# A change to a kernel

A Trainium2 kernel in Tile. Each change is traced through the code before it is run; then its result is given, and at the end why.

## The inputs

From the reference program:

~~~python
kernel_name = 'mk_conv_preact_d2_conv_nchw512_8a238e'
~~~

The reference program's inputs, by name, type and shape:

~~~text
x: float32 [8, 512, 32, 32]
L0_conv_cv1_w: float32 [512, 512, 1, 1]
L0_conv_cv1_bn: float32 [4, 512]
L0_conv_cv2_w: float32 [512, 1024, 1, 1]
L0_conv_cv2_bn: float32 [4, 512]
L0_conv_m_cv1_w: float32 [2, 256, 256, 3, 3]
L0_conv_m_cv1_bn: float32 [2, 4, 256]
L0_conv_m_qkv_w: float32 [2, 768, 256, 1, 1]
L0_conv_m_rw: float32 [2, 1, 4, 64, 1, 32]
L0_conv_m_rh: float32 [2, 1, 4, 64, 32, 1]
L0_conv_m_cv2_w: float32 [2, 256, 256, 1, 1]
L0_conv_m_cv2_bn: float32 [2, 4, 256]
L1_conv_conv: float32 [512, 512, 1, 1]
L1_conv_S: float32 [512, 16]
L1_conv_T: float32 [512, 16]
~~~

## The kernel

This version passes the check below. Lines that stand in the diff are not repeated here, as marked.

~~~python
from contextlib import ExitStack
import concourse.bass as bass
import concourse.tile as tile
from concourse import mybir
from concourse.bass import ts
from concourse.masks import make_identity
from concourse._compat import with_exitstack
F32 = mybir.dt.float32
AF = mybir.ActivationFunctionType
ALU = mybir.AluOpType
AX = mybir.AxisListType
PSUM = bass.MemoryType.PSUM
P = 128
NB = 8
CT = 4
IT = 2
F = 32
HW = F * F
HALF = 512
# ... lines 20 to 83 stand in the diff
    nc.gpsimd.memset(ones, 1.0)
    mhalf = const.tile([P, BN_ALL], F32, name="mhalf")
    nc.gpsimd.memset(mhalf, -0.5)
    gmat = const.tile([P, P], F32, name="gmat")
    nc.gpsimd.memset(gmat, 1.0 / 16.0)
# ... lines 89 to 118 stand in the diff
            nc.vector.tensor_copy(self.gm, ps[:, :CT])
            self.d = small.tile([P, CT], F32, tag="gd", name=f"gd_{self.name}")
            nc.vector.tensor_tensor(self.d, self.mv[:, :, 0], self.gm, ALU.subtract)
            nc.vector.tensor_tensor(self.d, self.d, self.d, ALU.mult)
            nc.vector.tensor_tensor(self.d, self.d, self.mv[:, :, 1], ALU.add)
        def var(self):
            ps = bank(f"gv_{self.name}")
            nc.tensor.matmul(ps[:, :CT], gmat, self.d, start=True, stop=True)
            v = small.tile([P, CT], F32, tag="gv", name=f"gvs_{self.name}")
            nc.vector.tensor_scalar_add(v, ps[:, :CT], 1e-5)
# ... lines 129 to 322 stand in the diff
        nc.vector.tensor_copy(gi, gi_i)
        full = [P, 2 * CT, NG]
        sc = s_sb.rearrange("p a k g -> p (a k) g")
        cols = small.tile([P, 4, 2 * CT], F32, tag="cols", bufs=1, name="cols")
        top, rsum, gain, idx = (cols[:, j] for j in range(4))
        def wide(v):
            return v.unsqueeze(2).to_broadcast(full)
        e, oh, lower = scr[:, 1], scr[:, 2], scr[:, 3]
        nc.vector.tensor_reduce(top, sc, AX.X, ALU.max)
        nc.vector.tensor_tensor(e, sc, wide(top), ALU.subtract)
        nc.scalar.activation(e, e, AF.Exp)
        nc.vector.tensor_reduce(rsum, e, AX.X, ALU.add)
        nc.vector.reciprocal(rsum, rsum)
        nc.vector.tensor_tensor(e, e, wide(rsum), ALU.mult)
        nc.vector.tensor_reduce(gain, e, AX.X, ALU.max)
        nc.vector.tensor_tensor(oh, e, wide(gain), ALU.is_equal)
        nc.vector.tensor_tensor(oh, oh, gi, ALU.mult)
# ... lines 340 to 346 stand in the diff
                nc.tensor.transpose(ps[:NG, ts(k, P)], oh[:, CT * a + k], ident)
            nc.vector.tensor_copy(oht[:, a], ps[:NG])
# ... lines 349 to 355 stand in the diff
        )
        rank = small.tile([P, CT], F32, tag="rank", bufs=1, name="rank")
        for k in range(CT):
            ps = bank(f"rank_{k}")
            terms = [(ones, lower[:, CT + c]) for c in range(CT)] + [(ones, oh[:, CT + c]) for c in range(k)]
            terms.append((tri, oh[:, CT + k]))
            for n, (w, rhs) in enumerate(terms):
# ... lines 363 to 422 stand in the diff
    from concourse.bass_utils import run_bass_kernel_spmd
    a = {k: np.asarray(v) for k, v in inputs.items()}
    def tiled(w):
        w = w.reshape(*w.shape[:-2], -1, P, w.shape[-1])
# ... lines 427 to 440 stand in the diff
        "rw": a["L0_conv_m_rw"].reshape(NBLK, IT, P, F).transpose(2, 0, 1, 3),
        "rh": a["L0_conv_m_rh"].reshape(NBLK, IT, P, F).transpose(2, 0, 1, 3),
        "conv": tiled(a["L1_conv_conv"][:, :, 0, 0]),
        "s": tiled(a["L1_conv_S"]),
        "t": tiled(a["L1_conv_T"]),
    }
    nc = bacc.Bacc("TRN2", target_bir_lowering=False, num_devices=1)
    given, args = {}, []
    for name, v in arrays.items():
# ... lines 450 to 457 stand in the diff
~~~

## The check

Each version is built for the chip and then run in the instruction-level simulator with its race detector on. The run must end, and the outputs must be finite and agree with the reference within bounds. A version can fail by a data race, a semaphore race, a deadlock, NaN or inf, wrong values, a read of memory that it has not written, or a refusal by the build. The simulator fills memory that was never written with NaN and refuses most reads of bytes that still belong to an earlier tile. Tile gives a tile its slot at its first write; tiles of one tag take their slots in the order in which the code first writes them, while other ready work may be reordered; a deadlock over slots is found when the kernel is built.

## Change 1, to the kernel above

~~~diff
--- before.py
+++ after.py
@@ -20,64 +20,54 @@
 NBLK = 2
 HD = 64
 NG = 16
-QB = 256
-KP = 4
+KT = 8
+NGR = 17
 BN_CV1, BN_CV2, BN_M1, BN_M2, BN_ALL = 0, 4, 8, 12, 16
 @with_exitstack
 def conv_preact_kernel(ctx: ExitStack, tc: tile.TileContext, x, cv1, cv2, mcv1, qkv, mcv2, bn, rw, rh, conv, s_in, t_in, out):
     nc = tc.nc
-    const = ctx.enter_context(tc.tile_pool(name="const", bufs=1))
-    big = ctx.enter_context(tc.tile_pool(name="big", bufs=6))
-    mid = ctx.enter_context(tc.tile_pool(name="mid", bufs=2))
-    stp = ctx.enter_context(tc.tile_pool(name="stp", bufs=9))
-    wst = ctx.enter_context(tc.tile_pool(name="wst", bufs=2))
-    xpool = ctx.enter_context(tc.tile_pool(name="xpool", bufs=8))
-    small = ctx.enter_context(tc.tile_pool(name="small", bufs=2))
-    ps_a = ctx.enter_context(tc.tile_pool(name="ps_a", bufs=2, space=PSUM))
-    ps_t = ctx.enter_context(tc.tile_pool(name="ps_t", bufs=2, space=PSUM))
-    ps_o = ctx.enter_context(tc.tile_pool(name="ps_o", bufs=2, space=PSUM))
-    def big_tile(name, shape=(P, 2, HW)):
-        return big.tile(list(shape), F32, tag="big", name=name)
-    def mid_tile(name, shape=(P, HW)):
-        return mid.tile(list(shape), F32, tag="mid", name=name)
-    def acc_tile(name):
-        return ps_a.tile([P, 2, HALF], F32, tag="acc", name=name)
+    stt = nc.vector.scalar_tensor_tensor
+    def pool(name, bufs, **kw):
+        return ctx.enter_context(tc.tile_pool(name=name, bufs=bufs, **kw))
+    const = pool("const", 1)
+    dram = pool("dram", 1, space=bass.MemoryType.DRAM)
+    small = pool("small", 2)
+    qkvp = pool("qkvp", 2)
+    stp = pool("stp", 9)
+    one = pool("one", 1)
+    wp = pool("wp", 4)
+    gx = pool("gx", 4)
+    gy = pool("gy", 4)
+    gr = pool("gr", 2)
+    tp = pool("tp", 3)
+    wt = pool("wt", 3)
+    ps_l = pool("ps_l", 1, space=PSUM)
+    ps_m = pool("ps_m", 1, space=PSUM)
+    ps_o = pool("ps_o", 1, space=PSUM)
+    ps_f = pool("ps_f", 3, space=PSUM)
+    def pair(p, tag, name):
+        return p.tile([P, 2, HALF], F32, tag=tag, name=name)
     def bank(name):
-        return ps_t.tile([P, HALF], F32, tag="bank", name=name)
-    def whole(ps):
-        return ps.rearrange("p h n -> p (h n)")
-    def rows(ap):
-        return ap.rearrange("p (r c) -> p r c", c=F)
-    def load_x(n):
-        tiles = []
-        for k in range(CT):
-            t = xpool.tile([P, HW], F32, tag="x", name=f"x_{n}_{k}")
-            nc.sync.dma_start(out=t, in_=x[n, ts(k, P), :])
-            tiles.append(t)
-        return tiles
-    xs = load_x(0)
+        return ps_f.tile([P, HALF], F32, tag="bank", name=name)
+    def half_tile(name):
+        return tp.tile([P, HALF], F32, tag="t", name=name)
+    def flat(t):
+        return t.rearrange("p a b -> p (a b)")
+    def load(dst, src):
+        nc.sync.dma_start(out=dst, in_=src)
+    def weights(name, shape, src):
+        t = wp.tile([P, *shape], F32, tag="w", name=name)
+        load(t, src)
+        return t
     bn_sb = const.tile([P, 4, BN_ALL], F32, name="bn_sb")
-    nc.scalar.dma_start(out=bn_sb, in_=bn)
-    w_cv1 = const.tile([P, CT, 512], F32, name="w_cv1")
-    nc.scalar.dma_start(out=w_cv1, in_=cv1)
     s_sb = const.tile([P, 2, CT, NG], F32, name="s_sb")
-    nc.scalar.dma_start(out=s_sb[:, 0], in_=s_in)
-    nc.scalar.dma_start(out=s_sb[:, 1], in_=t_in)
-    w_qkv = [const.tile([P, IT, 768], F32, name=f"w_qkv_{i}") for i in range(NBLK)]
-    w_m2 = [const.tile([P, IT, 256], F32, name=f"w_m2_{i}") for i in range(NBLK)]
     rw_sb = const.tile([P, NBLK, IT, F], F32, name="rw_sb")
     rh_sb = const.tile([P, NBLK, IT, F], F32, name="rh_sb")
-    def load_weights():
-        nc.scalar.dma_start(out=w_qkv[0], in_=qkv[0])
-        nc.scalar.dma_start(out=rw_sb, in_=rw)
-        nc.scalar.dma_start(out=rh_sb, in_=rh)
-        nc.scalar.dma_start(out=w_m2[0], in_=mcv2[0])
-        nc.sync.dma_start(out=w_qkv[1], in_=qkv[1])
-        nc.sync.dma_start(out=w_m2[1], in_=mcv2[1])
-    def stream(name, source, shape):
-        t = wst.tile([P, *shape], F32, tag="wst", name=name)
-        nc.sync.dma_start(out=t, in_=source)
-        return t
+    w_m1 = [[dram.tile([P, IT, IT, 3, P], F32, name=f"w_m1_{i}_{r}") for r in range(6)] for i in range(NBLK)]
+    w_l1 = [dram.tile([P, CT, 256], F32, name=f"w_l1_{c}") for c in range(2)]
+    r_dram = [dram.tile([P, IT, HW], F32, name=f"r_{i}") for i in range(NBLK)]
+    y_dram = [[dram.tile([P, IT, HW], F32, name=f"y_{n}_{j}") for j in range(4)] for n in range(NB)]
+    x2_dram = [dram.tile([P, 2, CT, HALF], F32, name=f"x2_{n}") for n in range(NB)]
     ident = const.tile([P, P], F32, name="ident")
     make_identity(nc, ident)
     ones = const.tile([P, P], F32, name="ones")
@@ -89,30 +79,28 @@
     g3 = gmat.rearrange("p (g e) -> p g e", e=16)
     nc.gpsimd.affine_select(out=g3, in_=g3, pattern=[[-16, 8], [0, 16]], compare_op=ALU.is_ge, fill=0.0, base=0, channel_multiplier=1)
     nc.gpsimd.affine_select(out=g3, in_=g3, pattern=[[16, 8], [0, 16]], compare_op=ALU.is_ge, fill=0.0, base=15, channel_multiplier=-1)
-    ypad = [const.tile([P, IT, F + 2, F + 2], F32, name=f"ypad{i}") for i in range(NBLK)]
-    for t in ypad:
-        nc.vector.memset(t, 0.0)
-    def inside(i, k):
-        return ypad[i][:, k, 1 : F + 1, 1 : F + 1]
+    ybuf = const.tile([P, IT, F + 4, F], F32, name="ybuf")
+    nc.vector.memset(ybuf, 0.0)
+    planes = [const.tile([P, NGR, F + 2], F32, name=f"plane{j}") for j in range(4)]
+    for t in planes:
+        nc.gpsimd.memset(t, 0.0)
+    plane_count = [0]
+    def y_rows(c, h):
+        return ybuf[:, c, 1 + 16 * h : 17 + 16 * h].rearrange("p r x -> p (r x)")
     bn_s = const.tile([P, BN_ALL], F32, name="bn_s")
     bn_b = const.tile([P, BN_ALL], F32, name="bn_b")
-    nc.vector.tensor_scalar_add(bn_b, bn_sb[:, 3], 1e-3)
-    nc.gpsimd.tensor_tensor(bn_s, bn_b, mhalf, ALU.pow)
-    nc.vector.tensor_tensor(bn_s, bn_s, bn_sb[:, 0], ALU.mult)
-    nc.vector.tensor_tensor(bn_b, bn_sb[:, 2], bn_s, ALU.mult)
-    nc.vector.tensor_tensor(bn_b, bn_sb[:, 1], bn_b, ALU.subtract)
     def bn_silu(dst, src, col):
         nc.scalar.activation(dst, src, AF.Silu, bias=bn_b[:, col : col + 1], scale=bn_s[:, col : col + 1])
     class GroupNorm:
-        def __init__(self, name, tiles):
-            self.name, self.tiles = name, tiles
-            self.mv = small.tile([P, CT, 2], F32, tag="mv", name=f"mv_{name}")
-        def stats(self, k):
-            st = small.tile([P, 2, 6], F32, tag="st", name=f"st_{self.name}_{k}")
-            for h in range(2):
-                nc.vector.bn_stats(st[:, h], self.tiles[k][:, ts(h, HALF)])
-            nc.vector.bn_aggr(self.mv[:, k], st.rearrange("p h s -> p (h s)"))
+        def __init__(self, name):
+            self.name = name
+            self.st = small.tile([P, CT, 2, 6], F32, tag="st", bufs=3, name=f"st_{name}")
+        def stats(self, k, h, src):
+            nc.vector.bn_stats(self.st[:, k, h], src)
         def mean(self):
+            self.mv = small.tile([P, CT, 2], F32, tag="mv", name=f"mv_{self.name}")
+            for k in range(CT):
+                nc.vector.bn_aggr(self.mv[:, k], self.st[:, k].rearrange("p h s -> p (h s)"))
             ps = bank(f"gm_{self.name}")
             nc.tensor.matmul(ps[:, :CT], gmat, self.mv[:, :, 0], start=True, stop=True)
             self.gm = small.tile([P, CT], F32, tag="gm", name=f"gms_{self.name}")
@@ -129,194 +117,319 @@
             self.rstd = small.tile([P, CT], F32, tag="gr", name=f"gr_{self.name}")
             nc.gpsimd.tensor_tensor(self.rstd, v, mhalf[:, :CT], ALU.pow)
             self.off = small.tile([P, CT], F32, tag="go", name=f"go_{self.name}")
-            nc.vector.scalar_tensor_tensor(self.off, self.gm, -1.0, self.rstd, ALU.mult, ALU.mult)
-        def apply(self):
-            xn = [big_tile(f"xn_{self.name}_{j}") for j in range(2)]
-            for k in range(CT):
-                nc.vector.tensor_scalar(
-                    xn[k // 2][:, k % 2], self.tiles[k], self.rstd[:, k : k + 1], self.off[:, k : k + 1], ALU.mult, ALU.add
+            stt(self.off, self.gm, -1.0, self.rstd, ALU.mult, ALU.mult)
+        def apply(self, k, dst, src):
+            nc.vector.tensor_scalar(dst, src, self.rstd[:, k : k + 1], self.off[:, k : k + 1], ALU.mult, ALU.add)
+    def accumulate(ps, terms):
+        for n, (w, moving) in enumerate(terms):
+            nc.tensor.matmul(ps, w, moving, start=(n == 0), stop=(n == len(terms) - 1))
+            if n % 2 and n < len(terms) - 1:
+                yield 1.72
+        yield 1.72 if len(terms) % 2 == 0 else 0.86
+    class Image:
+        def __init__(self, n):
+            self.n = n
+        def load_x(self):
+            n = self.n
+            self.gn0 = GroupNorm(f"a{n}")
+            self.xs = {}
+            for h in range(2):
+                for kp in range(2):
+                    t = pair(gx, "gx", f"x_{n}_{h}_{kp}")
+                    load(t, x[n, kp, :, :, ts(h, HALF)])
+                    for k in range(2):
+                        self.gn0.stats(2 * kp + k, h, t[:, k])
+                    self.xs[h, kp] = t
+        def norm_x(self):
+            self.gn0.mean()
+            self.gn0.var()
+            for (h, kp), t in self.xs.items():
+                for k in range(2):
+                    self.gn0.apply(2 * kp + k, t[:, k], t[:, k])
+        def conv1(self, cp):
+            n = self.n
+            w = weights(f"w_cv1_{n}_{cp}", (CT, 256), cv1[cp])
+            for h in range(2):
+                for co in range(IT):
+                    ps = bank(f"cv1_{n}_{cp}_{co}_{h}")
+                    yield from accumulate(ps, [(w[:, k, ts(co, P)], self.xs[h, k // 2][:, k % 2]) for k in range(CT)])
+                    dst = half_tile(f"y0_{n}_{co}_{h}") if cp == 0 else y_rows(co, h)
+                    bn_silu(dst, ps, BN_CV1 + IT * cp + co)
+                    load(y_dram[n][cp][:, co, ts(h, HALF)], dst)
+        def conv3(self, i):
+            n = self.n
+            name = f"{n}_{i}"
+            groups = ybuf.rearrange("p c r x -> p (c r x)").rearrange("p (g r x) -> p g r x", r=4, x=F)
+            d = [groups[:, 0:NGR, r] for r in range(4)] + [groups[:, 1 : NGR + 1, r] for r in range(2)]
+            def temp(nm):
+                return wt.tile([P, NGR, F], F32, tag="wt", name=f"{nm}_{name}")
+            def plane():
+                plane_count[0] += 1
+                return planes[plane_count[0] % 4]
+            def inner(u):
+                return u[:, :, 1 : F + 1]
+            def product(r, u):
+                w = weights(f"w_m1_{name}_{r}", (IT, IT, 3, P), w_m1[i][r])
+                ps = bank(f"m1_{name}_{r}")
+                terms = [(c, dx) for c in range(IT) for dx in range(3)]
+                for co in range(IT):
+                    for j, (c, dx) in enumerate(terms):
+                        nc.tensor.matmul(
+                            ps[:, ts(co, 256)].rearrange("p (t x) -> p t x", x=F),
+                            w[:, co, c, dx],
+                            u[:, 9 * c : 9 * c + 8, dx : dx + F],
+                            start=(j == 0),
+                            stop=(j == len(terms) - 1),
+                        )
+                        if j % 3 == 2 and (co, j) != (1, 5):
+                            yield 1.33
+                yield 1.33
+                self.ps = ps
+            z = self.z = qkvp.tile([P, IT, HW], F32, tag="z", bufs=1, name=f"z_{name}")
+            y4 = z.rearrange("p c (t j x) -> p (c t) j x", j=4, x=F)
+            y = [y4[:, :, j] for j in range(4)]
+            def tx(ap):
+                return ap.rearrange("p (g x) -> p g x", x=F)
+            mm, ss, dd = (pair(gx, "gx", f"{q}_{name}") for q in ("mm", "ss", "dd"))
+            a, b = temp("a"), temp("b")
+            stt(a, d[2], -4.0, d[4], ALU.mult, ALU.add)
+            stt(b, d[1], -4.0, d[3], ALU.mult, ALU.add)
+            u1, u2 = plane(), plane()
+            nc.vector.tensor_tensor(inner(u1), a, b, ALU.add)
+            nc.vector.tensor_tensor(inner(u2), a, b, ALU.subtract)
+            a, b = temp("a2"), temp("b2")
+            nc.vector.tensor_tensor(a, d[4], d[2], ALU.subtract)
+            nc.vector.tensor_tensor(b, d[3], d[1], ALU.subtract)
+            u3, u4 = plane(), plane()
+            stt(inner(u3), b, 2.0, a, ALU.mult, ALU.add)
+            stt(inner(u4), b, -2.0, a, ALU.mult, ALU.add)
+            yield from product(1, u1)
+            nc.scalar.copy(mm[:, 0], self.ps)
+            yield from product(2, u2)
+            u0, u5 = plane(), plane()
+            nc.gpsimd.tensor_tensor(inner(u0), d[0], d[2], ALU.subtract)
+            nc.gpsimd.tensor_tensor(inner(u5), d[5], d[3], ALU.subtract)
+            stt(inner(u0), inner(u0), 4.0, a, ALU.mult, ALU.add)
+            stt(inner(u5), b, -4.0, inner(u5), ALU.mult, ALU.add)
+            nc.vector.tensor_tensor(ss[:, 0], mm[:, 0], self.ps, ALU.add)
+            nc.vector.tensor_tensor(dd[:, 0], mm[:, 0], self.ps, ALU.subtract)
+            yield from product(3, u3)
+            nc.scalar.copy(mm[:, 1], self.ps)
+            yield from product(4, u4)
+            nc.vector.tensor_tensor(ss[:, 1], mm[:, 1], self.ps, ALU.add)
+            nc.vector.tensor_tensor(dd[:, 1], mm[:, 1], self.ps, ALU.subtract)
+            stt(y[1], tx(dd[:, 1]), 2.0, tx(dd[:, 0]), ALU.mult, ALU.add)
+            stt(y[2], tx(ss[:, 1]), 4.0, tx(ss[:, 0]), ALU.mult, ALU.add)
+            nc.vector.tensor_tensor(ss[:, 0], ss[:, 0], ss[:, 1], ALU.add)
+            stt(dd[:, 0], dd[:, 1], 8.0, dd[:, 0], ALU.mult, ALU.add)
+            yield from product(0, u0)
+            nc.vector.tensor_tensor(y[0], tx(self.ps), tx(ss[:, 0]), ALU.add)
+            yield from product(5, u5)
+            nc.vector.tensor_tensor(y[3], tx(self.ps), tx(dd[:, 0]), ALU.add)
+            for co in range(IT):
+                bn_silu(z[:, co], z[:, co], BN_M1 + IT * i + co)
+        def project(self, i):
+            name = f"{self.n}_{i}"
+            z = self.z
+            self.q = qkvp.tile([P, IT, HW], F32, tag="q", name=f"q_{name}")
+            self.k = qkvp.tile([P, IT, HW], F32, tag="k", name=f"k_{name}")
+            self.v = qkvp.tile([P, KT, 256], F32, tag="v", name=f"v_{name}")
+            load(self.k, r_dram[i])
+            w = weights(f"w_qkv_{name}", (IT, 768), qkv[i])
+            for hp in range(IT):
+                for sel in (1, 0):
+                    for h in range(2):
+                        ps = bank(f"qk_{name}_{hp}_{sel}_{h}")
+                        yield from accumulate(
+                            ps, [(w[:, c, ts(IT * sel + hp, P)], z[:, c, ts(h, HALF)]) for c in range(IT)]
+                        )
+                        if sel == 0:
+                            nc.scalar.mul(self.q[:, hp, ts(h, HALF)], ps, HD**-0.5)
+                        else:
+                            dst = self.k[:, hp, ts(h, HALF)]
+                            nc.vector.tensor_tensor(dst, ps, dst, ALU.add)
+                if hp == 0:
+                    for j2 in range(KT // 2):
+                        ps = bank(f"v_{name}_{j2}")
+                        for j in range(2):
+                            for c in range(IT):
+                                nc.tensor.matmul(
+                                    ps[:, ts(j, 256)],
+                                    z[:, c, ts(2 * j2 + j, P)],
+                                    w[:, c, 512:768],
+                                    start=(c == 0),
+                                    stop=(c == IT - 1),
+                                )
+                        yield 1.77
+                        nc.scalar.copy(flat(self.v[:, 2 * j2 : 2 * j2 + 2]), ps)
+        def conv_m2(self, i):
+            n = self.n
+            name = f"{n}_{i}"
+            w = weights(f"w_m2_{name}", (IT, 256), mcv2[i])
+            q = self.q
+            for h in range(2):
+                res = pair(gr, "gr", f"res_{name}_{h}")
+                load(res, y_dram[n][1 + i][:, :, ts(h, HALF)])
+                for co in range(IT):
+                    ps = bank(f"m2_{name}_{co}_{h}")
+                    yield from accumulate(ps, [(w[:, c, ts(co, P)], q[:, c, ts(h, HALF)]) for c in range(IT)])
+                    t = half_tile(f"m2s_{name}_{co}_{h}")
+                    bn_silu(t, ps, BN_M2 + IT * i + co)
+                    dst = y_rows(co, h) if i == 0 else res[:, co]
+                    nc.vector.tensor_tensor(dst, res[:, co], t, ALU.add)
+                    load(y_dram[n][2 + i][:, co, ts(h, HALF)], dst)
+        def conv2(self, h):
+            n = self.n
+            if h == 0:
+                self.gn1 = GroupNorm(f"b{n}")
+            ys = []
+            for j in range(4):
+                t = pair(gy, "gy", f"y_{n}_{h}_{j}")
+                load(t, y_dram[n][j][:, :, ts(h, HALF)])
+                ys.append(t)
+            for cp in range(2):
+                res = pair(gr, "gr", f"xr_{n}_{h}_{cp}")
+                load(res, x[n, cp, :, :, ts(h, HALF)])
+                for c in range(2):
+                    co = 2 * cp + c
+                    w = weights(f"w_cv2_{n}_{h}_{co}", (2 * CT, P), cv2[co])
+                    ps = bank(f"cv2_{n}_{h}_{co}")
+                    yield from accumulate(ps, [(w[:, k], ys[k // 2][:, k % 2]) for k in range(2 * CT)])
+                    t = half_tile(f"cv2s_{n}_{h}_{co}")
+                    bn_silu(t, ps, BN_CV2 + co)
+                    nc.vector.tensor_tensor(res[:, c], res[:, c], t, ALU.add)
+                    self.gn1.stats(co, h, res[:, c])
+                load(x2_dram[n][:, h, 2 * cp : 2 * cp + 2], res)
+        def norm_x2(self):
+            self.gn1.mean()
+            self.gn1.var()
+        def last(self, h):
+            n = self.n
+            x2, xn = [], []
+            for kp in range(2):
+                t = pair(gy, "gy", f"x2_{n}_{h}_{kp}")
+                load(t, x2_dram[n][:, h, 2 * kp : 2 * kp + 2])
+                u = pair(gy, "gy", f"xn_{n}_{h}_{kp}")
+                for k in range(2):
+                    self.gn1.apply(2 * kp + k, u[:, k], t[:, k])
+                x2.append(t)
+                xn.append(u)
+            for cp in range(2):
+                w = weights(f"w_l1_{n}_{h}_{cp}", (CT, 256), w_l1[cp])
+                for c in range(2):
+                    ps = bank(f"l1_{n}_{h}_{2 * cp + c}")
+                    yield from accumulate(ps, [(w[:, k, ts(c, P)], xn[k // 2][:, k % 2]) for k in range(CT)])
+                    nc.vector.tensor_tensor(x2[cp][:, c], ps, x2[cp][:, c], ALU.add)
+                load(out[n, cp, :, :, ts(h, HALF)], x2[cp])
+    class Unit:
+        def __init__(self, im, i, hp, half):
+            self.name = f"{im.n}_{i}_{hp}_{half}"
+            self.im, self.hp, self.half = im, hp, half
+            self.st, self.mx = [], None
+        def begin(self):
+            self.q, self.k, self.v = self.im.q, self.im.k, self.im.v
+        def logits(self, t):
+            if t == 0:
+                self.begin()
+            lg = pair(ps_l, "lg", f"lg_{self.name}_{t}")
+            for h in range(2):
+                r = slice(HD * h, HD * h + HD)
+                nc.tensor.matmul(
+                    lg[:, h], self.k[r, self.hp, ts(t, P)], self.q[r, self.hp, ts(self.half, HALF)], start=True, stop=True
                 )
-            return xn
-    def accumulate(ps, terms):
-        for n, (w, rhs) in enumerate(terms):
-            for h in range(2):
-                moving = rhs(h)
-                dst = ps[:, h]
-                if len(moving.shape) == 3:
-                    dst = rows(dst)
-                nc.tensor.matmul(dst, w, moving, start=(n == 0), stop=(n == len(terms) - 1))
-    def flat(t):
-        return lambda h: t[:, ts(h, HALF)]
-    def window(i, k, dy, dx):
-        return lambda h: ypad[i][:, k, 16 * h + dy : 16 * h + dy + 16, dx : dx + F]
-    def conv1(n, xn, after=()):
-        y0 = big_tile(f"y0_{n}")
-        for co in range(CT):
-            ps = acc_tile(f"cv1_{n}_{co}")
-            accumulate(ps, [(w_cv1[:, k, ts(co, P)], flat(xn[k // 2][:, k % 2])) for k in range(CT)])
-            if co < IT:
-                bn_silu(y0[:, co], whole(ps), BN_CV1 + co)
-            else:
-                bn_silu(inside(0, co - IT), rows(whole(ps)), BN_CV1 + co)
-            if co < len(after):
-                after[co]()
-        return y0
-    class Unit:
-        def __init__(self, name, q, k, vt, hp, iq):
-            self.name = f"{name}_{hp}_{iq}"
-            self.q, self.k, self.vt, self.hp, self.iq = q, k, vt, hp, iq
-            self.st, self.mx, self.acc = [], None, None
-        def logits(self, t):
-            ps = acc_tile(f"lg_{self.name}_{t}")
-            for kt in range(2):
-                for h in range(2):
-                    r = slice(HD * h, HD * h + HD)
-                    nc.tensor.matmul(
-                        ps[:, h, ts(kt, QB)],
-                        self.k[r, self.hp, ts(2 * t + kt, P)],
-                        self.q[r, self.hp, ts(self.iq, QB)],
-                        start=True,
-                        stop=True,
-                    )
-            st = stp.tile([P, 2, 2, QB], F32, tag="st", name=f"st_{self.name}_{t}")
-            nc.scalar.copy(st.rearrange("p h k i -> p (h k i)"), whole(ps))
+            st = pair(stp, "st", f"st_{self.name}_{t}")
+            nc.scalar.copy(flat(st), flat(lg))
             self.st.append(st)
             if t == 1:
-                self.mx = stp.tile([P, 2, 2, QB], F32, tag="mx", bufs=1, name=f"mx_{self.name}")
-                nc.vector.tensor_tensor(self.mx, self.st[0], st, ALU.max)
+                self.mx = pair(one, "mx", f"mx_{self.name}")
+                nc.vector.tensor_tensor(flat(self.mx), flat(self.st[0]), flat(lg), ALU.max)
             elif t > 1:
-                nc.vector.tensor_tensor(self.mx, self.mx, st, ALU.max)
-        def maximum(self):
-            top = self.mx[:, :, 0]
-            nc.vector.tensor_tensor(top, top, self.mx[:, :, 1], ALU.max)
-            mt = bank(f"mt_{self.name}").rearrange("p (c i) -> p c i", i=P)
-            for c in range(4):
-                nc.tensor.transpose(mt[:, c], self.mx[:, c // 2, 0, ts(c % 2, P)], ident)
-            nm = small.tile([P, 4], F32, tag="nm", name=f"nm_{self.name}")
-            nc.vector.tensor_reduce(nm, mt, AX.X, ALU.max, negate=True)
-            self.mb = bank(f"mb_{self.name}")
-            for c in range(4):
-                nc.tensor.transpose(self.mb[:, ts(c, P)], nm[:, c : c + 1].to_broadcast([P, P]), ident)
+                nc.vector.tensor_tensor(flat(self.mx), flat(self.mx), flat(lg), ALU.max)
+        def top(self):
+            self.nm = small.tile([P, 2, 4], F32, tag="nm", name=f"nm_{self.name}")
+            for h in range(2):
+                mt = bank(f"mt_{self.name}_{h}").rearrange("p (c i) -> p c i", i=P)
+                for c in range(4):
+                    nc.tensor.transpose(mt[:, c], self.mx[:, h, ts(c, P)], ident)
+                nc.vector.tensor_reduce(self.nm[:, h], mt, AX.X, ALU.max, negate=True)
+        def spread(self):
+            self.mb = pair(ps_m, "mb", f"mb_{self.name}")
+            for h in range(2):
+                for c in range(4):
+                    nc.tensor.transpose(self.mb[:, h, ts(c, P)], self.nm[:, h, c : c + 1].to_broadcast([P, P]), ident)
         def soften(self, t):
-            st = self.st[t]
-            mb = self.mb.rearrange("p (h i) -> p h i", i=QB).unsqueeze(2).to_broadcast([P, 2, 2, QB])
-            nc.vector.tensor_tensor(st, st, mb, ALU.add)
-            one = st.rearrange("p h k i -> p (h k i)")
-            nc.scalar.activation(one, one, AF.Exp)
+            st = flat(self.st[t])
+            nc.vector.tensor_tensor(st, st, flat(self.mb), ALU.add)
+            nc.scalar.activation(st, st, AF.Exp)
             if t == 1:
-                self.acc = stp.tile([P, 2, 2, QB], F32, tag="acc", bufs=1, name=f"sum_{self.name}")
-                nc.gpsimd.tensor_tensor(self.acc, self.st[0], st, ALU.add)
+                self.acc = pair(one, "acc", f"sum_{self.name}")
+                nc.gpsimd.tensor_tensor(flat(self.acc), flat(self.st[0]), st, ALU.add)
             elif t > 1:
-                nc.gpsimd.tensor_tensor(self.acc, self.acc, st, ALU.add)
+                nc.gpsimd.tensor_tensor(flat(self.acc), flat(self.acc), st, ALU.add)
         def values(self, t):
             if t == 0:
-                self.po = ps_o.tile([P, 2, QB], F32, tag="po", name=f"po_{self.name}")
-            for kt in range(2):
-                for h in range(2):
-                    c0 = P * self.hp + HD * h
-                    nc.tensor.matmul(
-                        self.po[HD * h : HD * h + HD, 0],
-                        self.vt[:, 2 * t + kt, c0 : c0 + HD],
-                        self.st[t][:, h, kt],
-                        start=(t == 0 and kt == 0),
-                        stop=(t == KP - 1 and kt == 1),
-                    )
+                self.po = ps_o.tile([P, HALF], F32, tag="po", name=f"po_{self.name}")
+            for h in range(2):
+                c0 = P * self.hp + HD * h
+                nc.tensor.matmul(
+                    self.po[HD * h : HD * h + HD],
+                    self.v[:, t, c0 : c0 + HD],
+                    self.st[t][:, h],
+                    start=(t == 0),
+                    stop=(t == KT - 1),
+                )
         def finish(self):
-            half = self.acc[:, :, 0]
-            nc.gpsimd.tensor_tensor(half, half, self.acc[:, :, 1], ALU.add)
-            for h in range(2):
-                nc.tensor.matmul(
-                    self.po[HD * h : HD * h + HD, 1], ones[:, :HD], self.acc[:, h, 0], start=True, stop=True
-                )
-            rb = small.tile([P, QB], F32, tag="rb", name=f"rb_{self.name}")
-            nc.vector.reciprocal(rb, self.po[:, 1])
-            nc.vector.tensor_tensor(self.q[:, self.hp, ts(self.iq, QB)], self.po[:, 0], rb, ALU.mult)
-    def attention(name, q, k, vt):
-        units = [Unit(name, q, k, vt, hp, iq) for hp in range(IT) for iq in range(HW // QB)]
-        for t in range(KP):
-            units[0].logits(t)
-        units[0].maximum()
-        for u, nxt in zip(units, units[1:] + [None]):
-            for t in range(KP):
-                if nxt:
-                    nxt.logits(t)
-                u.soften(t)
-                u.values(t)
-            if nxt:
-                nxt.maximum()
-            u.finish()
-    def block(n, i, after=()):
-        name = f"{n}_{i}"
-        z = big_tile(f"z_{name}")
-        k = big_tile(f"k_{name}")
+            den = bank(f"den_{self.name}")
+            for h in range(2):
+                nc.tensor.matmul(den[HD * h : HD * h + HD], ones[:, :HD], self.acc[:, h], start=True, stop=True)
+            rb = small.tile([P, HALF], F32, tag="rb", bufs=1, name=f"rb_{self.name}")
+            nc.vector.reciprocal(rb, den)
+            nc.vector.tensor_tensor(self.q[:, self.hp, ts(self.half, HALF)], self.po, rb, ALU.mult)
+    def small_parameters():
+        nc.scalar.dma_start(out=bn_sb, in_=bn)
+        nc.scalar.dma_start(out=rw_sb, in_=rw)
+        nc.scalar.dma_start(out=rh_sb, in_=rh)
+        nc.scalar.dma_start(out=s_sb[:, 0], in_=s_in)
+        nc.scalar.dma_start(out=s_sb[:, 1], in_=t_in)
+        nc.vector.tensor_scalar_add(bn_b, bn_sb[:, 3], 1e-3)
+        nc.gpsimd.tensor_tensor(bn_s, bn_b, mhalf, ALU.pow)
+        nc.vector.tensor_tensor(bn_s, bn_s, bn_sb[:, 0], ALU.mult)
+        nc.vector.tensor_tensor(bn_b, bn_sb[:, 2], bn_s, ALU.mult)
+        nc.vector.tensor_tensor(bn_b, bn_sb[:, 1], bn_b, ALU.subtract)
+    def positions(i):
         for hp in range(IT):
+            t = pair(stp, "st", f"r_{i}_{hp}")
             nc.gpsimd.tensor_tensor(
-                rows(k[:, hp]),
+                flat(t).rearrange("p (r c) -> p r c", c=F),
                 rw_sb[:, i, hp].unsqueeze(1).to_broadcast([P, F, F]),
                 rh_sb[:, i, hp].unsqueeze(2).to_broadcast([P, F, F]),
                 ALU.add,
             )
+            load(r_dram[i][:, hp], flat(t))
+    def transform_weights(i):
         for co in range(IT):
-            w_m1 = stream(f"w_m1_{name}_{co}", mcv1[i, co], (IT, 9, P))
-            ps = acc_tile(f"m1_{name}_{co}")
-            accumulate(ps, [(w_m1[:, c, t], window(i, c, t // 3, t % 3)) for c in range(IT) for t in range(9)])
-            bn_silu(z[:, co], whole(ps), BN_M1 + IT * i + co)
-            if co < len(after):
-                after[co]()
-        q = big_tile(f"q_{name}")
-        for hp in range(IT):
-            for sel in range(2):
-                ps = acc_tile(f"qk_{name}_{hp}_{sel}")
-                accumulate(ps, [(w_qkv[i][:, c, ts(IT * sel + hp, P)], flat(z[:, c])) for c in range(IT)])
-                if sel == 0:
-                    nc.scalar.mul(q[:, hp], whole(ps), HD**-0.5)
-                else:
-                    nc.vector.tensor_tensor(k[:, hp], whole(ps), k[:, hp], ALU.add)
-        vt = big_tile(f"vt_{name}", (P, HW // P, 256))
-        for j4 in range(2):
-            ps = acc_tile(f"v_{name}_{j4}")
-            for j in range(4):
-                for c in range(IT):
-                    nc.tensor.matmul(
-                        ps[:, j // 2, ts(j % 2, 256)],
-                        z[:, c, ts(4 * j4 + j, P)],
-                        w_qkv[i][:, c, 512:768],
-                        start=(c == 0),
-                        stop=(c == IT - 1),
-                    )
-            dst = vt[:, 4 * j4 : 4 * j4 + 4].rearrange("p j c -> p (j c)")
-            if j4 == 0:
-                nc.vector.tensor_copy(dst, whole(ps))
-            else:
-                nc.scalar.copy(dst, whole(ps))
-        attention(name, q, k, vt)
-        y = None if i < NBLK - 1 else big_tile(f"y3_{n}")
-        for co in range(IT):
-            ps = acc_tile(f"m2_{name}_{co}")
-            accumulate(ps, [(w_m2[i][:, c, ts(co, P)], flat(q[:, c])) for c in range(IT)])
-            t = mid_tile(f"m2s_{name}_{co}")
-            bn_silu(t, whole(ps), BN_M2 + IT * i + co)
-            dst = inside(i + 1, co) if y is None else rows(y[:, co])
-            nc.vector.tensor_tensor(dst, inside(i, co), rows(t), ALU.add)
-        return y
-    def conv2(n, tiles, y0, y3, gn):
-        for co in range(CT):
-            w_cv2 = stream(f"w_cv2_{n}_{co}", cv2[co], (2 * CT, P))
-            ps = acc_tile(f"cv2_{n}_{co}")
-            terms = [(w_cv2[:, c], flat(y0[:, c])) for c in range(IT)]
-            for i in range(NBLK):
-                terms += [(w_cv2[:, IT * (i + 1) + c], window(i, c, 1, 1)) for c in range(IT)]
-            terms += [(w_cv2[:, IT * 3 + c], flat(y3[:, c])) for c in range(IT)]
-            accumulate(ps, terms)
-            t = mid_tile(f"cv2s_{n}_{co}")
-            bn_silu(t, whole(ps), BN_CV2 + co)
-            nc.vector.tensor_tensor(tiles[co], tiles[co], t, ALU.add)
-            gn.stats(co)
-    w_l1 = const.tile([P, CT, 512], F32, name="w_l1")
+            def piece(nm):
+                return flat(pair(stp, "st", f"{nm}_{i}_{co}"))[:, : IT * 3 * P]
+            w0, w1, w2 = (piece(f"raw{dy}") for dy in range(3))
+            for dy, t in enumerate((w0, w1, w2)):
+                load(t, mcv1[i, co, dy])
+            a, e, g1, c, f, g3 = (piece(nm) for nm in ("ga", "ge", "g1", "gc", "gf", "g3"))
+            nc.scalar.mul(a, w1, 1.0 / 6.0)
+            nc.gpsimd.tensor_tensor(e, w0, w2, ALU.add)
+            stt(g1, e, -1.0 / 6.0, a, ALU.mult, ALU.subtract)
+            stt(e, e, -1.0 / 6.0, a, ALU.mult, ALU.add)
+            nc.scalar.mul(a, w0, 0.25)
+            nc.scalar.mul(c, w1, 1.0 / 12.0)
+            stt(f, w0, 0.25, w2, ALU.mult, ALU.add)
+            stt(g3, f, 1.0 / 6.0, c, ALU.mult, ALU.add)
+            stt(f, f, 1.0 / 6.0, c, ALU.mult, ALU.subtract)
+            for r, t in enumerate((a, g1, e, g3, f, w2)):
+                load(w_m1[i][r][:, co].rearrange("p c t o -> p (c t o)"), t)
     def last_weights():
-        weff = big_tile("weff", (P, CT, 512))
-        nc.sync.dma_start(out=weff, in_=conv)
-        scr = mid_tile("scr", (P, 8, 2 * CT, NG))
+        weff = [pair(stp, "st", f"weff_{j}") for j in range(2)]
+        for j in range(2):
+            load(weff[j], conv[:, 2 * j : 2 * j + 2])
+        scr = flat(pair(stp, "st", "scr")).rearrange("p (a k g) -> p a k g", a=8, g=NG)
         gi = scr[:, 0]
         gi_i = scr[:, 7].bitcast(mybir.dt.int32)
         nc.gpsimd.iota(gi_i, pattern=[[0, 2 * CT], [1, NG]], base=-NG, channel_multiplier=0)
@@ -340,7 +453,7 @@
         nc.vector.tensor_reduce(idx, oh, AX.X, ALU.min)
         nc.vector.tensor_tensor(oh, gi, wide(idx), ALU.is_equal)
         nc.vector.tensor_tensor(lower, gi, wide(idx), ALU.is_gt)
-        oht = mid_tile("oht", (NG, 2, HALF))
+        oht = pair(stp, "st", "oht")[:NG]
         for a in range(2):
             ps = bank(f"oht_{a}")
             for k in range(CT):
@@ -349,7 +462,8 @@
         for k in range(CT):
             ps = bank(f"mask_{k}")
             nc.tensor.matmul(ps, oht[:, 1, ts(k, P)], oht[:, 0], start=True, stop=True)
-            nc.vector.scalar_tensor_tensor(weff[:, k], weff[:, k], gain[:, CT + k : CT + k + 1], ps, ALU.mult, ALU.mult)
+            wk = weff[k // 2][:, k % 2]
+            stt(wk, wk, gain[:, CT + k : CT + k + 1], ps, ALU.mult, ALU.mult)
         tri = small.tile([P, P], F32, tag="tri", bufs=1, name="tri")
         nc.gpsimd.affine_select(
             out=tri, in_=ones, pattern=[[1, P]], compare_op=ALU.is_gt, fill=0.0, base=0, channel_multiplier=-1
@@ -363,60 +477,129 @@
                 nc.tensor.matmul(ps[:, :NG], w, rhs, start=(n == 0), stop=(n == len(terms) - 1))
             nc.vector.tensor_tensor(e[:, k], ps[:, :NG], oh[:, CT + k], ALU.mult)
         nc.vector.tensor_reduce(rank, e[:, :CT], AX.X, ALU.add)
-        io = mid_tile("io", (P, 2, HALF))
+        io = pair(stp, "st", "io")
         io_i = io[:, 1].bitcast(mybir.dt.int32)
         nc.gpsimd.iota(io_i, pattern=[[1, HALF]], base=0, channel_multiplier=0)
         nc.vector.tensor_copy(io[:, 0], io_i)
-        perm = big_tile("perm", (P, CT, 512))
+        perm = [pair(stp, "st", f"perm_{j}") for j in range(2)]
         for k in range(CT):
-            nc.vector.tensor_scalar(perm[:, k], io[:, 0], rank[:, k : k + 1], None, ALU.is_equal)
-        w1 = big_tile("w1", (P, CT, 512))
+            nc.vector.tensor_scalar(perm[k // 2][:, k % 2], io[:, 0], rank[:, k : k + 1], None, ALU.is_equal)
+        w1 = [pair(stp, "st", f"w1_{j}") for j in range(2)]
         for o in range(CT):
             ps = bank(f"w1_{o}")
             for k in range(CT):
-                nc.tensor.matmul(ps, perm[:, k, ts(o, P)], weff[:, k], start=(k == 0), stop=(k == CT - 1))
-            nc.vector.tensor_copy(w1[:, o], ps)
+                nc.tensor.matmul(
+                    ps, perm[k // 2][:, k % 2, ts(o, P)], weff[k // 2][:, k % 2], start=(k == 0), stop=(k == CT - 1)
+                )
+            nc.vector.tensor_copy(w1[o // 2][:, o % 2], ps)
         for i in range(CT):
             ps = bank(f"w2_{i}")
             for k in range(CT):
-                nc.tensor.matmul(ps, w1[:, k, ts(i, P)], perm[:, k], start=(k == 0), stop=(k == CT - 1))
-            nc.vector.tensor_scalar(w_l1[:, i], ps, gain[:, i : i + 1], None, ALU.mult)
-    def last_conv(n, tiles, gn):
-        xn = gn.apply()
-        for co in range(CT):
-            ps = acc_tile(f"l1_{n}_{co}")
-            accumulate(ps, [(w_l1[:, k, ts(co, P)], flat(xn[k // 2][:, k % 2])) for k in range(CT)])
-            nc.vector.tensor_tensor(tiles[co], whole(ps), tiles[co], ALU.add)
-            nc.sync.dma_start(out=out[n, ts(co, P), :], in_=tiles[co])
-    gn0 = GroupNorm("a0", xs)
-    for k in range(CT):
-        gn0.stats(k)
-    gn0.mean()
-    gn0.var()
-    load_weights()
-    y0 = conv1(0, gn0.apply())
+                nc.tensor.matmul(
+                    ps, w1[k // 2][:, k % 2, ts(i, P)], perm[k // 2][:, k % 2], start=(k == 0), stop=(k == CT - 1)
+                )
+            t = half_tile(f"wl_{i}")
+            nc.vector.tensor_scalar(t, ps, gain[:, i : i + 1], None, ALU.mult)
+            for c in range(2):
+                load(w_l1[c][:, i], t[:, ts(c, 256)])
+    images = [Image(n) for n in range(NB)]
+    slots = []
+    for p in range(0, NB, 2):
+        slots += [(images[p], 0), (images[p + 1], 0), (images[p], 1), (images[p + 1], 1)]
+    units = [Unit(im, i, hp, half) for im, i in slots for hp in range(IT) for half in range(2)]
+    def run(g):
+        for _ in g:
+            pass
+    def background(im):
+        yield 28.0, im.conv2(0)
+        yield 28.0, im.conv2(1)
+        def tail(h):
+            if h == 0:
+                im.norm_x2()
+            yield from im.last(h)
+        yield 14.0, tail(0)
+        yield 14.0, tail(1)
+    queue = []
+    def call(f, *a):
+        f(*a)
+        return
+        yield
+    def slot_filler(s):
+        todo = []
+        if s + 1 < len(slots):
+            im, i = slots[s + 1]
+            if i == 0:
+                todo += [(0.0, call(im.load_x)), (0.0, call(im.norm_x))]
+                todo += [(14.0, im.conv1(1)), (14.0, im.conv1(0))]
+            else:
+                todo += [(7.0, im.conv_m2(0))]
+            todo += [(32.0, im.conv3(i)), (21.0, im.project(i))]
+        if s > 0 and slots[s - 1][1] == 1:
+            im = slots[s - 1][0]
+            todo.append((7.0, im.conv_m2(1)))
+            queue.extend(background(im))
+        total = sum(c for c, _ in todo)
+        target = 116.0 if s < len(slots) - 1 else 1e9
+        extra = []
+        while queue and total + queue[0][0] <= target + 10.0:
+            c, g = queue.pop(0)
+            extra.append((c, g))
+            total += c
+        if s + 1 < len(slots) and slots[s + 1][1] == 1 and extra:
+            todo[1:1] = extra[:1]
+            todo += extra[1:]
+        else:
+            todo += extra
+        return total, todo
+    small_parameters()
+    images[0].load_x()
+    transform_weights(0)
+    images[0].norm_x()
+    run(images[0].conv1(1))
+    run(images[0].conv1(0))
+    positions(0)
     last_weights()
-    for n in range(NB):
-        last = n == NB - 1
-        nxt = None if last else load_x(n + 1)
-        block(n, 0)
-        if last:
-            y3 = block(n, 1)
-        else:
-            gn0 = GroupNorm(f"a{n + 1}", nxt)
-            for k in range(CT):
-                gn0.stats(k)
-            y3 = block(n, 1, after=(gn0.mean, gn0.var))
-            xn = gn0.apply()
-        gn1 = GroupNorm(f"b{n}", xs)
-        conv2(n, xs, y0, y3, gn1)
-        if last:
-            gn1.mean()
-            gn1.var()
-        else:
-            y0 = conv1(n + 1, xn, after=(lambda: None, gn1.mean, gn1.var))
-        last_conv(n, xs, gn1)
-        xs = nxt
+    run(images[0].conv3(0))
+    transform_weights(1)
+    positions(1)
+    run(images[0].project(0))
+    for t in range(KT):
+        units[0].logits(t)
+    for s in range(len(slots)):
+        total, todo = slot_filler(s)
+        state = {"done": 0.0}
+        def filler():
+            for _, g in todo:
+                for cost in g:
+                    state["done"] += cost
+                    yield
+        fill = filler()
+        def advance(share):
+            while state["done"] < share * total:
+                if next(fill, "end") == "end":
+                    break
+        steps = 4 * (KT + 2)
+        for j in range(4):
+            u = units[4 * s + j]
+            nxt = units[4 * s + j + 1] if 4 * s + j + 1 < len(units) else None
+            base = j * (KT + 2)
+            u.top()
+            advance((base + 1) / steps)
+            u.spread()
+            for t in range(KT):
+                advance((base + 1.5 + t) / steps)
+                u.soften(t)
+                u.values(t)
+                if nxt:
+                    nxt.logits(t)
+            u.finish()
+            advance((base + KT + 2) / steps)
+        for _ in fill:
+            pass
+    im = images[NB - 1]
+    run(im.conv_m2(1))
+    for _, g in list(queue) + list(background(im)):
+        run(g)
 def kernel(**inputs):
     import numpy as np
     import concourse.bacc as bacc
@@ -427,14 +610,16 @@
         return np.swapaxes(w, -3, -2)
     def bn_cols(p):
         return p.reshape(4, -1, P).transpose(2, 0, 1)
+    def halves(w):
+        return w.reshape(P, -1, 2, 256).transpose(2, 0, 1, 3)
     m1, m2 = a["L0_conv_m_cv1_bn"], a["L0_conv_m_cv2_bn"]
     bns = [a["L0_conv_cv1_bn"], a["L0_conv_cv2_bn"], *m1, *m2]
-    taps = a["L0_conv_m_cv1_w"].reshape(NBLK, IT, P, IT, P, 9).transpose(0, 1, 4, 3, 5, 2)
+    taps = a["L0_conv_m_cv1_w"].reshape(NBLK, IT, P, IT, P, 3, 3).transpose(0, 1, 5, 4, 3, 6, 2)
     arrays = {
-        "x": a["x"].reshape(NB, 512, HW),
-        "cv1": tiled(a["L0_conv_cv1_w"][:, :, 0, 0].T),
+        "x": a["x"].reshape(NB, 2, 2, P, HW).transpose(0, 1, 3, 2, 4),
+        "cv1": halves(tiled(a["L0_conv_cv1_w"][:, :, 0, 0].T)),
         "cv2": a["L0_conv_cv2_w"][:, :, 0, 0].reshape(CT, P, 2 * CT, P).transpose(0, 3, 2, 1),
-        "mcv1": taps,
+        "mcv1": taps.reshape(NBLK, IT, 3, P, IT * 3 * P),
         "qkv": tiled(a["L0_conv_m_qkv_w"][:, :, :, 0, 0].transpose(0, 2, 1)),
         "mcv2": tiled(a["L0_conv_m_cv2_w"][:, :, :, 0, 0].transpose(0, 2, 1)),
         "bn": np.concatenate([bn_cols(p) for p in bns], axis=2),
@@ -450,8 +635,8 @@
         v = np.ascontiguousarray(v)
         given[f"in_{name}"] = v
         args.append(nc.dram_tensor(f"in_{name}", v.shape, mybir.dt.from_np(v.dtype), kind="ExternalInput").ap())
-    args.append(nc.dram_tensor("out_0", (NB, 512, HW), F32, kind="ExternalOutput").ap())
+    args.append(nc.dram_tensor("out_0", (NB, 2, P, 2, HW), F32, kind="ExternalOutput").ap())
     with tile.TileContext(nc) as tc:
         conv_preact_kernel(tc, *args)
     r = run_bass_kernel_spmd(nc, [given], core_ids=[0])
-    return r.results[0]["out_0"].reshape(NB, 512, F, F)
+    return r.results[0]["out_0"].transpose(0, 1, 3, 2, 4).reshape(NB, 512, F, F)
~~~

### Trace

1. The diff, hunk by hunk.
 - Pools: tag `w` 4 slots, `gx` 4, `gy` 4, `gr` 2, `t` 3, `wt` 3, `st` 9. `q`, `k` and `v` have 2 each in `qkvp`, and `z` has 1. PSUM tags are `lg`, `mb`, `po` and `bank` (3).
 - New DRAM tiles are `w_m1`, `w_l1`, `r_dram`, `y_dram` and `x2_dram`.
 - `ybuf` and four `planes` replace `ypad`. GroupNorm keeps all its statistics in one tile.
 - The work moves into `Image` generators (`conv1`, `conv3`, `project`, `conv_m2`, `conv2`, `last`). `Unit` handles 512 queries and 8 key tiles.
 - `transform_weights` and `positions` are new, and `last_weights` now uses `st` tiles.
 - The driver interleaves the units with a filler.
 - The host layouts of `x`, `cv1`, `mcv1` and the output change.

2. PSUM space. `lg` is 2 banks, `mb` 2, `po` 1, `bank` 3: 8 of 8 banks, so it fits exactly.

3. SBUF bytes per partition.
 - const: 256+512+512+512+512+512+64+512+9216+9248+128 = 21984.
 - small: about 3600.
 - qkvp: 6·8192+8192 = 57344.
 - stp 36864, one 8192, wp 4·6144 = 24576.
 - gx 16384, gy 16384, gr 8192, tp 6144, wt 6528.
 - The total is about 206192. The Trainium skill's SBUF page gives about 208 KiB usable (212992), so about 6.6 KiB remains.

4. Is the 3x3 convolution still the same function? It is now F(4,3) along rows.
 - Input side: `a=-4d2+d4` and `b=-4d1+d3` give u1 and u2. `a2=d4-d2` and `b2=d3-d1` give u3 and u4 with factors ±2. `u0=4(d0-d2)+a2` and `u5=-4·b2+(d5-d3)`. All six match the standard transform.
 - Weight side: w0/4, -(w0+w1+w2)/6, (-w0+w1-w2)/6, w0/24±w1/12+w2/6, w2. All match.
 - Output side: factors 2, 4, 8 and the sums match.
 - Geometry: `ybuf` holds 2·36·32 = 2304 = 18·4·32 elements. The groups for `c=1` are 9 to 16, inside the 17 of a plane. The arithmetic closes.

5. Operand legality. `soften` reads `st` in SBUF and `mb` in PSUM; `mm` with `self.ps` and `po` with `rb` each have one PSUM tensor. GpSimd reads only SBUF. In `po`, heads 0 and 1 occupy partitions 0–63 and 64–127, which are different quadrants, so their interleaved groups do not clear each other's bits (the Trainium skill's PSUM page). In `product`, group `co=0` ends before `co=1` starts. Nothing is found here.

6. Do the nine `st` slots suffice? A unit holds 8. `nxt.logits(t)` follows `u.values(t)`, which releases one. `transform_weights` needs 9 per `co`, all released by their own stores. This closes.

7. Does `project` run far enough before the next slot's first unit reads `im.q`? Take s=0.
 - `todo` is 14+14+32+21, so `total` = 81 and the queue is empty.
 - Actual yields: `conv1` twice gives 8·3.44 = 27.52. `conv3` gives 24·1.33 = 31.92. Together 59.44.
 - At j=3, t=0 the threshold is 31.5/40·81 = 63.79. The `project` yields reach 61.16, 62.88 and 64.60, where `advance` stops.
 - The third yield belongs to `sel=0, h=0`. It comes inside `accumulate`, before `nc.scalar.mul(self.q[:, hp, ts(h, HALF)], ps, HD**-0.5)` is issued.
 - Next, `nxt.logits(0)` for units[4] runs `begin()`, takes the new `im.q`, and reads `self.q[r, 0, 0:512]`. No line has written it yet. In code order, the read precedes the tile's first write.
 This is a real fault. Since a slot comes only at the first write, the read has no slot, and the later write is ordered behind the read. Which message the check gives for that is not shown.

8. Other slots for the same question. At s=1 the total is 60 and the threshold 47.25. `conv_m2(0)` (6.88) plus `conv3` reach 38.80, and `project` then passes four q/k yields and one of 1.77 to 47.45. Both `q` halves of hp 0 are written by then. At s=3 the total is 88+28 = 116 and the threshold 91.35, past `project`. Only s=0 has the early read.

9. Lifetimes of tag `q`, 2 slots. The slots list is 0:(im0,0), 1:(im1,0), 2:(im0,1), 3:(im1,1), 4:(im2,0). Call the tiles q0 to q4.
 - s=1: `todo += [(7.0, im.conv_m2(0))]` comes before `project(1)`, so q0 is released before q2 is written.
 - s=2: `conv_m2(0)` of image 1 releases q1 before q3 is written. This closes too.
 - s=3: the next slot has i=0, so `todo` is load, norm, `conv1`, `conv1`, `conv3(0)`, `project(0)`. Only afterwards comes `todo.append((7.0, im.conv_m2(1)))` for image 0, the last reader of q2. Extras are appended behind, since `slots[4][1]` is 0.
 While `project(0)` of image 2 wants q4, q2 awaits `conv_m2(1)` and q3 is in use by the running units. Both slots are held.

10. Can the scheduler escape by moving `conv_m2(1)` ahead? Its `w_m2` load can proceed, but its matmuls need `bank` tiles, which must be first written after every `bank` tile of `project`.
 - hp 0, `sel=1`: both banks drain into `k`, because the k tile of slot 2 is free.
 - hp 0, `sel=0`: banks h=0 and h=1 wait for `nc.scalar.mul` into q4. Two of three banks are held.
 - The `v` banks and hp 1 `sel=1` pass through the third bank.
 - hp 1, `sel=0`, h=0: the third bank is held by a copy into q4.
 - The next bank, hp 1 `sel=0` h=1, gets no slot, and `m2_0_1_0_0` stands behind it.
 The cycle is q4 → release of q2 → `conv_m2(1)` → a `bank` slot → the copies into q4. Interleaved `mt` and `den` banks stand in the same order and free none of the three. q3 cannot help either: its last reader is `conv_m2(1)` in the filler of s=4.

11. Remaining places. `gx` is held by `xs` only through `conv1`, before `mm`, `ss` and `dd`. `gy` uses 4 per `conv2` or `last` half. `z` has its last read in `project`, before the next `conv3`. No further fault is found.

12. Weighing. Two faults follow from the printed lines: the early read of `q` at s=0, and the slot cycle at s=3. The cycle holds on every schedule and is found at the build, before the simulator could meet an unwritten byte. The early read also leaves a first write ordered behind a read without a slot, although the simulator might name that a read of unwritten memory. The forecast is a deadlock over slots, with the unwritten read as the alternative.

Verdict before the run: it deadlocks (chance of passing: 4 in 100).

### Result

The version deadlocked.

~~~text
DeadlockException: Deadlock detected!
Tile xr_0_0_0_3658 (needed by I-3659, InstDMACopy from kernel.py::57) is waiting for a slot of tag 'gr' of pool 'gr' (bufs=2); all of that tag's slots are held by res_0_1_0_3587, res_0_1_1_3620.
Tile w_cv2_0_0_2_3747 (needed by I-3748, InstDMACopy from kernel.py::57) is waiting for a slot of tag 'w' of pool 'wp' (bufs=4); all of that tag's slots are held by w_cv2_0_0_0_3660, w_cv2_0_0_1_3694, w_m2_0_1_3585, w_qkv_2_0_3440.
Tile q_2_0_3436 (needed by I-3472, InstActivation from kernel.py::247) is waiting for a slot of tag 'q' of pool 'qkvp' (bufs=2); all of that tag's slots are held by q_0_1_2049, q_1_1_2737.
Tile qk_2_0_1_0_1_3570 (needed by I-3571, InstMatmult from kernel.py::125) is waiting for a slot of tag 'bank' of pool 'ps_f' (bufs=3); all of that tag's slots are held by qk_2_0_0_0_0_3469, qk_2_0_0_0_1_3473, qk_2_0_1_0_0_3555.
Tile k_2_1_5137 (needed by I-5139, InstDMACopy from kernel.py::57) is waiting for a slot of tag 'k' of pool 'qkvp' (bufs=2); all of that tag's slots are held by k_2_0_3437, k_3_0_4310.
If the tiles on a line above must be live at the same time, raise bufs= for their tag or give some of them another tag.
  line 639, in kernel: with tile.TileContext(nc) as tc:
~~~

## Trying a fix

Steps 9 and 10 found this cycle: `q_2_0_3436` waits on `q_0_1_2049`, whose reader `conv_m2(1)` stands behind `project`, while three `qk_2_0` tiles hold `bank`. That reader must precede `project`. Step 7's early read at s=0 needs its own guard before `nxt.logits`.

~~~diff
--- before.py
+++ after.py
@@ -130,4 +130,5 @@
         def __init__(self, n):
             self.n = n
+            self.placed = None
         def load_x(self):
             n = self.n
@@ -250,4 +251,5 @@
                             nc.vector.tensor_tensor(dst, ps, dst, ALU.add)
                 if hp == 0:
+                    self.placed = i
                     for j2 in range(KT // 2):
                         ps = bank(f"v_{name}_{j2}")
@@ -325,5 +327,5 @@
         def __init__(self, im, i, hp, half):
             self.name = f"{im.n}_{i}_{hp}_{half}"
-            self.im, self.hp, self.half = im, hp, half
+            self.im, self.i, self.hp, self.half = im, i, hp, half
             self.st, self.mx = [], None
         def begin(self):
@@ -537,5 +539,5 @@
         if s > 0 and slots[s - 1][1] == 1:
             im = slots[s - 1][0]
-            todo.append((7.0, im.conv_m2(1)))
+            todo.insert(0, (7.0, im.conv_m2(1)))
             queue.extend(background(im))
         total = sum(c for c, _ in todo)
@@ -592,4 +594,6 @@
                 u.values(t)
                 if nxt:
+                    while nxt.im.placed != nxt.i and next(fill, "end") != "end":
+                        pass
                     nxt.logits(t)
             u.finish()
~~~

`conv_m2(1)` now releases the old `q` before the next `project` writes one, at s=3, s=4 and their repeats. It writes `res`, not `ybuf`, so moving it disturbs no convolution input. At s=0 the guard draws the filler past both `q` halves of hp 0. No tile is added and no total changes. The risk is a wrong value or a race in the large rewrite, which no run has yet reached. Chance of passing: 77 in 100.

The patched version passed the check.

The pass confirms that `conv_m2(1)` placed first ends the slot cycle; the patched version was not run on a chip. The guard was not tested alone, so its need is argued from step 7 and not proven. For the check the patch cures the fault and keeps the interleaving. It gives up only the old place of `conv_m2(1)` and some pacing at s=0. No other place to mend shows.

## Why change 1 failed

The check states the deciding rule: tiles of one tag are first written in code order, so a last reader cannot release its tile when it needs a later tile of a tag whose slots can be freed only after that release. Before the change, each `block` ran its second convolution right after `attention`, ahead of the next `q`.

The second fault's rule is that a later write is ordered behind a read that precedes it in code order, so the read of `q` has to follow the write in code order.

On a chip. The build stops while the instructions are being ordered, so no program exists and nothing reaches a chip.

The trace in hindsight. The trace's forecast was right, and steps 9 and 10 decided it: the message names the two holders of `q` and the three banks that step 10 derived. Two reasons in step 6 are false, though its conclusion stands. `values(0)` does not release `st[0]`, because `soften(1)` still reads it for `acc`, so `nxt.logits(0)` takes the ninth slot. In `transform_weights`, `raw0`, `raw1` and `gc` have no store and are released by their last compute readers.

The second fault, in step 7, recounts correctly: 59.44 after `conv3`, a threshold of 63.79, and a stop at 64.60 before the `q` copy. The failing run neither confirms nor refutes it, since the message does not name that read and the deadlock ended the build. The patched version lacks it: the guard draws the filler on until `placed` is set, which comes after both `q` copies of hp 0. Its pass shows that the two changes suffice together, not that the guard was needed. Step 12's doubt over which fault is reported is settled by the message.

To carry over. When a change interleaves generators that share tags, list for each filler slot which queued piece is the last reader of the tile whose slot the new one needs. Check that it is issued before the piece that first writes the new one, or that it needs no tile whose slot waits, directly or through others, for that write. Where a cost budget paces the filler, also compare the summed yields with the threshold at the point where the new tile is first read.
